# A change to a kernel

A Trainium2 kernel in raw Bass. Each change is traced through the code before it is run; then its result is given, and at the end why.

## The inputs

From the reference program:

~~~python
kernel_name = 'mk_conv_preact_d2_conv_nchw384_r2_940166'
~~~

The reference program's inputs, by name, type and shape:

~~~text
x: float32 [32, 192, 56, 56]
L0_conv_weight: float32 [192, 1, 31, 31]
L0_conv_bias_term: float32 [192]
L1_conv_weight_coord: float32 [1, 4, 2]
L1_conv_radius: float32 [1, 4, 1, 1]
L1_conv_weights: float32 [1, 192, 4]
~~~

## The kernel

This version passes the check below. Parts that the changes do not touch are left out, as marked.

~~~python
from contextlib import ExitStack
import concourse.bass as bass
from concourse import mybir
ALU = mybir.AluOpType
ACT = mybir.ActivationFunctionType
AX_X = mybir.AxisListType.X
F32 = mybir.dt.float32
F32R = mybir.dt.float32r
P = 128
B, C, H, W = 32, 192, 56, 56
GROUPS = 32
CG = C // GROUPS
BANDS = 4
HB = 16
HB_LAST = H - (BANDS - 1) * HB
RUN = HB * W
HALF = RUN // 2
HALVES = H * W // HALF
M = 2 * H
JW = W // 2
N = JW * B
BANK = 512
JH = JW // 2
WP = W + 2
JE = JH + 1
N_X = 2 * JE * B
N_OP = N_X + JE * B
CP = 96
CT = C // CP
K1, K2 = 31, 11
POINTS = 4
EPS = 1e-5
X_RING = 4
H_RING = 3
P_RING = 2
T_RING = 2
AHEAD = 2
FIRST, SECOND = 1, 2
PATTERN = ([(FIRST, 0), (FIRST, 1)] + [x for c in range(CG - 2) for x in ((SECOND, c), (FIRST, c + 2))]
           + [(SECOND, CG - 2), (SECOND, CG - 1)])
SLOTS = len(PATTERN)
FIRST_SLOTS = [s for s in range(SLOTS) if PATTERN[s][0] == FIRST]
SECOND_SLOTS = [s for s in range(SLOTS) if PATTERN[s][0] == SECOND]
NORM_STEPS = 24
class Filter:
    def __init__(self, K, first_pair):
        self.K = K
        self.pad = K // 2
        self.first_pair = first_pair
        self.offset = -1 - 2 * first_pair
        self.d0 = -((self.pad + self.offset + 1) // 2)
        self.D = (self.pad - self.offset + 1) // 2 - self.d0 + 1
        assert self.d0 % 2 == 0 and self.D % 2 == 0
        self.ms = range(self.d0 // 2, self.d0 // 2 + self.D // 2)
# ... lines 55 to 64 left out
        self.padded = self.L * self.period + self.margin * self.cell
    def taps(self, parity_in, parity_out):
        rest = parity_in - parity_out + self.offset + self.pad
        column = rest % 2
        return column, (column - rest) // 2 - self.d0, len(range(column, self.K, 2))
    def products(self):
        even, odd = (0, JE), (JE, JH)
        x0, x1 = (even, odd) if self.first_pair == 0 else (odd, even)
        return [
            (x0[0], 0, x0[1], JH + 1, [(m, 2 * m - self.d0) for m in self.ms]),
            (x1[0], self.first_pair, x1[1], JH, [(m, 2 * m + 1 - self.d0) for m in self.ms]),
            (2 * JE, -1, JE, JH, [(m, self.D + m - self.ms[0]) for m in self.ms]),
        ]
def slots(i):
    if isinstance(i, int) and i == 0:
        return FIRST_SLOTS
    if isinstance(i, int) and i == GROUPS:
        return SECOND_SLOTS
    return list(range(SLOTS))
def job(i, s):
    if isinstance(i, int) and i == 0:
        return FIRST_SLOTS.index(s)
    if isinstance(i, int) and i == GROUPS:
        return SLOTS * i - CG + SECOND_SLOTS.index(s)
    return i * SLOTS + (s - CG)
def channel(i, s):
    conv, c = PATTERN[s]
    return conv, (i if conv == FIRST else i - 1), c
def ring(i, s, size):
    return job(i if isinstance(i, int) else 1, s) % size
def later(i, s, k):
    here = slots(i)
    at = here.index(s) + k
    if at < len(here):
        return i, here[at]
    if isinstance(i, int) and i == GROUPS:
        return None
    return i + 1, slots(i + 1)[at - len(here)]
# ... lines 103 to 109 left out
MEASURED = {0: [0], 1: [1], 3: [2, 3], 5: [4, 5]}
NORM1_SLOT = FIRST_SLOTS[-1]
def norm2_slot(i):
    if isinstance(i, int) and i in (0, GROUPS):
        return None
    if isinstance(i, int) and i == GROUPS - 1:
        return SLOTS - AHEAD
    return SLOTS - 1
def norm2_ordinal(i):
    return 2 * GROUPS - 1 if isinstance(i, int) and i == GROUPS - 1 else i * 2 + 2
def positive(value):
    return not isinstance(value, int) or value > 0
def conv_norm_kernel(nc, x, weight1, bias, coord, radius, weight2, out):
    f1, f2 = Filter(K1, -1), Filter(K2, 0)
    with ExitStack() as ctx:
        def sb(name, shape, dt=F32):
            return ctx.enter_context(nc.sbuf_tensor(name, shape, dt))
        def sem(name):
            return ctx.enter_context(nc.semaphore(name))
        raw = sb("raw", [P, X_RING, CG * RUN])
        scratch = sb("scratch", [P, HB * WP])
        xt = sb("xt", [P, B + N_X])
        xs = sb("xs", [P, JE * B])
        x_hi = sb("x_hi", [P, H_RING, N_OP], F32R)
        x_lo = sb("x_lo", [P, H_RING, N_OP], F32R)
        p0 = sb("p0", [P, (JH + 1) * B])
        p1 = sb("p1", [P, JH * B])
        yt = sb("yt", [P, N])
        toep1 = sb("toep1", [P, T_RING, f1.block], F32R)
        toep2 = sb("toep2", [P, T_RING, f2.block], F32R)
        bias_all = sb("bias_all", [P, C])
        part1 = sb("part1", [P, 2, CG, 6])
        part2 = sb("part2", [P, 2, CG, 6])
        norm1 = sb("norm1", [P, 2])
        norm2 = sb("norm2", [P, 2])
# ... lines 145 to 147 left out
        small = sb("small", [B, 8])
# ... lines 149 to 157 left out
        acc = ctx.enter_context(nc.psum_tensor("acc", [P, P_RING, 3, BANK], F32))
        padded1 = nc.dram_tensor("padded1", [C, 2, f1.padded], F32)
        padded2 = nc.dram_tensor("padded2", [C, 2, f2.padded], F32)
        x_landed = sem("x_landed")
# ... lines 162 to 165 left out
        bufs_zeroed = sem("bufs_zeroed")
        area_zeroed = sem("area_zeroed")
        acc_zeroed = sem("acc_zeroed")
        last_band_zeroed = sem("last_band_zeroed")
        toep_zeroed = sem("toep_zeroed")
# ... lines 171 to 175 left out
        parts1_ready = sem("parts1_ready")
        parts2_ready = sem("parts2_ready")
        norm_chain = sem("norm_chain")
        var_ready = sem("var_ready")
        std_ready = sem("std_ready")
        xn_ready = sem("xn_ready")
        xt_ready = sem("xt_ready")
        xs_ready = sem("xs_ready")
        hi_ready = sem("hi_ready")
        lo_ready = sem("lo_ready")
        lo_sums_ready = sem("lo_sums_ready")
        conv_done = sem("conv_done")
        p01_done = sem("p01_done")
        p01_copied = sem("p01_copied")
        even_ready = sem("even_ready")
        odd_rest_ready = sem("odd_rest_ready")
        odd_ready = sem("odd_ready")
        y_ready = sem("y_ready")
        residual_added = sem("residual_added")
# ... lines 195 to 215 left out
        STAGES = [[(f1, 0, 0)], [(f1, 1, 0)], [(f2, 0, 0), (f2, 1, 2)]]
        LAID = [2 * sum(len(x) for x in STAGES[:k + 1]) for k in range(len(STAGES))]
        STORED = [2 + x for x in LAID]
        def x0_x1(tile):
            return tile.rearrange("p (j s b) -> p s j b", s=2, b=B)
        def apart(tile):
            return tile[:, 0:N_X].rearrange("p (s j b) -> p s j b", s=2, b=B)
        padded_image = scratch[:].rearrange("p (h w) -> p h w", w=WP)
        image = padded_image[:, :, 1:1 + W]
        def raw_rows(g, c):
            return raw_channel(g, c).rearrange("p (h w) -> p h w", w=W)
        def raw_channel(g, c):
            return raw[:, g % X_RING, c * RUN:(c + 1) * RUN]
        def band_rows(q):
            return HB if q < BANDS - 1 else HB_LAST
# ... lines 231 to 235 left out
        def blocks(tile):
            return tile.rearrange("p h (j e) -> p j h e", e=2)
# ... lines 238 to 299 left out
            def iteration(i):
                first = isinstance(i, int) and i == 0
                for s in slots(i):
                    n = job(i, s)
                    if positive(n):
                        sp.wait_ge(conv_done, n)
                        next_toeplitz(*earlier(i, s))
                    if first:
                        filters_and_first_loads(n)
                    if s == 1 and not (isinstance(i, int) and i < 2):
                        sp.wait_ge(residual_added, job(i, 0))
                        store(i - 2, CG // 2, CG)
                    if s == 4 and not (isinstance(i, int) and i + 2 >= GROUPS):
                        if positive(i - 1):
                            sp.wait_ge(out_stored, (i - 1) * (16 * BANDS * 2))
                        sp.wait_ge(x_landed, (i + 2) * (16 * BANDS))
                        load_x(i + 2)
                    if s == SECOND_SLOTS[CG // 2 - 1] + 2 and not first:
                        sp.wait_ge(residual_added, job(i, s - 2) + 1)
                        store(i - 1, 0, CG // 2)
# ... lines 320 to 332 left out
        def _(pool):
            def zero_last_band(g0, g1):
                missing = raw[B * (BANDS - 1):P, g0:g1].rearrange("p g (c n) -> p (g c) n", n=RUN)[:, :, HALF:RUN]
                nc.gpsimd.memset(missing, 0.0).then_inc(last_band_zeroed, 1)
            nc.gpsimd.memset(area[:, area_size // 2:], 0.0).then_inc(area_zeroed, 1)
            pool.wait_ge(area_zeroed, 1)
            nc.gpsimd.memset(toep1[:].bitcast(F32), 0.0).then_inc(toep_zeroed, 1)
            nc.gpsimd.memset(toep2[:].bitcast(F32), 0.0).then_inc(toep_zeroed, 1)
            pool.wait_ge(toep_zeroed, 2)
            zero_last_band(0, 1)
            pool.wait_ge(last_band_zeroed, 1)
            zero_last_band(1, X_RING)
            pool.wait_ge(last_band_zeroed, 2)
            def combine(i, s):
                n = job(i, s)
                pool.wait_ge(p01_copied, n * 2 + 2)
                if positive(n):
                    pool.wait_ge(y_ready, n)
                nc.gpsimd.tensor_tensor(x0_x1(yt[:])[:, 0], p0[:, 0:JH * B].rearrange("p (j b) -> p j b", b=B),
                                        p1[:].rearrange("p (j b) -> p j b", b=B), ALU.add).then_inc(even_ready, 1)
                pool.wait_ge(even_ready, n + 1)
                nc.gpsimd.tensor_tensor(p1[:], p0[:, B:(JH + 1) * B], p1[:], ALU.add).then_inc(odd_rest_ready, 1)
            def add_pairs(i, s):
                n = job(i, s)
                pool.wait_ge(xt_ready, n + 1)
                if positive(n):
                    pool.wait_ge(lo_sums_ready, n)
                start = B if PATTERN[s][0] == FIRST else 0
                pairs = x0_x1(xt[:, start:start + N_X])
                nc.gpsimd.tensor_tensor(xs[:].rearrange("p (j b) -> p j b", b=B), pairs[:, 0], pairs[:, 1], ALU.add
                                        ).then_inc(xs_ready, 1)
            def low_sums(i, s):
                n = job(i, s)
                h = ring(i, s, H_RING)
                pool.wait_ge(hi_ready, n * 2 + 2)
                nc.gpsimd.tensor_tensor(x_lo[:, h, N_X:N_OP], xs[:], x_hi[:, h, N_X:N_OP].bitcast(F32), ALU.subtract
                                        ).then_inc(lo_sums_ready, 1)
            for s in slots(0)[:AHEAD]:
                add_pairs(0, s)
                low_sums(0, s)
            def iteration(i):
                for s in slots(i):
                    combine(i, s)
                    after = later(i, s, AHEAD)
                    if after:
                        add_pairs(*after)
                        low_sums(*after)
            iteration(0)
            with pool.Fori(1, GROUPS - 1) as i:
                iteration(i)
            iteration(GROUPS - 1)
            iteration(GROUPS)
        @block.scalar
        def _(act):
            def high_part(i, s):
                n = job(i, s)
                act.wait_ge(xt_ready, n + 1)
                if positive(n - (H_RING - 1)):
                    act.wait_ge(conv_done, n - (H_RING - 1))
                h = ring(i, s, H_RING)
                nc.scalar.activation(apart(x_hi[:, h, :]), x0_x1(xt[:, B:B + N_X]), ACT.Copy).then_inc(hi_ready, 1)
                act.wait_ge(xs_ready, n + 1)
                nc.scalar.activation(x_hi[:, h, N_X:N_OP], xs[:], ACT.Copy).then_inc(hi_ready, 1)
            def copy_products(i, s):
                n = job(i, s)
                act.wait_ge(p01_done, n + 1)
                if positive(n):
                    act.wait_ge(odd_ready, n)
                acc_n = acc[:, ring(i, s, P_RING)]
                nc.scalar.activation(p0[:], acc_n[:, 0, 0:(JH + 1) * B], ACT.Copy).then_inc(p01_copied, 1)
                nc.scalar.activation(p1[:], acc_n[:, 1, 0:JH * B], ACT.Copy).then_inc(p01_copied, 1)
            def root(f):
                act.wait_ge(var_ready, f + 1)
                nc.scalar.activation(small[:, 5:6], small[:, 4:5], ACT.Sqrt).then_inc(std_ready, 1)
            def filters_high(k):
                done = LAID[k] - 2 * len(STAGES[k])
                if k > 0:
                    act.wait_ge(padded_stored, 16 * STORED[k - 1])
                else:
                    act.wait_ge(area_zeroed, 1)
                for f, t, place in STAGES[k]:
                    for e in range(2):
                        done += 1
                        act.wait_ge(taps_laid, done)
                        dst = padded_rows(f, place + e, 0).bitcast(F32R)
                        nc.scalar.activation(dst[:, :, :, 0:f.D], work(f, e), ACT.Copy).then_inc(w_hi_ready, 1)
                        nc.scalar.activation(dst[:, :, :, f.D:f.L], work_sums(f), ACT.Copy).then_inc(w_hi_ready, 1)
            filters_high(0)
            root(0)
            for s in slots(0)[:AHEAD]:
                high_part(0, s)
            def iteration(i):
                peeled = isinstance(i, int)
                for s in slots(i):
                    copy_products(i, s)
                    if s == NORM1_SLOT and not (peeled and (i == 0 or i >= GROUPS - 1)):
                        root(i * 2 + 1)
                    if s == norm2_slot(i):
                        root(norm2_ordinal(i))
                    after = later(i, s, AHEAD)
                    if after:
                        high_part(*after)
                    if peeled and i == 0:
                        k = job(i, s)
                        if k == CG - 1 - AHEAD:
                            root(1)
                        if k in (0, 2):
                            filters_high(k // 2 + 1)
                        if k == CG - 1:
                            root(2)
# ... lines 443 to 448 left out
        def _(dve):
            def normalisation(f, g, parts, parts_ready, norm):
                done = [0]
                def link(ins):
                    done[0] += 1
                    ins.then_inc(norm_chain, 1)
                def settle():
                    dve.wait_ge(norm_chain, f * NORM_STEPS + done[0])
                dve.wait_ge(parts_ready, (g + 1) * (2 * CG))
                nc.vector.memset(small[:, 1:2], 0.0)
                link(nc.vector.bn_aggr(agg[:, 0, :], parts[:, 0].rearrange("p c k -> p (c k)")))
# ... lines 460 to 490 left out
                for q in range(BANDS):
                    link(nc.vector.tensor_copy(norm[B * q:B * q + B, :], small[:, 6:8]))
                settle()
                assert done[0] == NORM_STEPS
            def statistics(parts, parts_ready, g, c):
                for k in range(2):
                    held = P if k == 0 else B * (BANDS - 1)
                    nc.vector.bn_stats(parts[0:held, k, c, :], raw_channel(g, c)[0:held, k * HALF:(k + 1) * HALF]
                                       ).then_inc(parts_ready, 1)
            def prepare(i, s):
                n = job(i, s)
                conv, g, c = channel(i, s)
                norm = norm1 if conv == FIRST else norm2
                if positive(n):
                    dve.wait_ge(xt_ready, n)
                if positive(n - AHEAD):
                    dve.wait_ge(residual_added, n - AHEAD)
                nc.vector.tensor_scalar(image, raw_rows(g, c), norm[:, 0:1], norm[:, 1:2],
                                        ALU.subtract, ALU.mult).then_inc(xn_ready, 1)
                dve.wait_ge(xn_ready, n + 1)
                if positive(n):
                    dve.wait_ge(lo_ready, n)
                    dve.wait_ge(xs_ready, n)
                nc.vector.transpose(xt[:, B:B + (JW + 1) * B].rearrange("p (j b) -> p j b", b=B),
                                    blocks(padded_image)[:, :, ::-1, :]).then_inc(xt_ready, 1)
            def low_part(i, s):
                n = job(i, s)
                h = ring(i, s, H_RING)
                dve.wait_ge(hi_ready, n * 2 + 1)
                nc.vector.tensor_tensor(apart(x_lo[:, h, :]), x0_x1(xt[:, B:B + N_X]),
                                        apart(x_hi[:, h, :].bitcast(F32)), ALU.subtract).then_inc(lo_ready, 1)
            def bring_back(i, s, prepared):
                n = job(i, s)
                dve.wait_ge(conv_done, n + 1)
                dve.wait_ge(odd_rest_ready, n + 1)
                nc.vector.tensor_tensor(x0_x1(yt[:])[:, 1],
                                        acc[:, ring(i, s, P_RING), 2, 0:JH * B].rearrange("p (j b) -> p j b", b=B),
                                        p1[:].rearrange("p (j b) -> p j b", b=B), ALU.subtract).then_inc(odd_ready, 1)
                dve.wait_ge(odd_ready, n + 1)
                dve.wait_ge(xt_ready, prepared)
                if positive(n):
                    dve.wait_ge(residual_added, n)
                nc.vector.transpose(blocks(image), yt[:].rearrange("p (j b) -> p j b", b=B)).then_inc(y_ready, 1)
            def add_residual(i, s):
                n = job(i, s)
                conv, g, c = channel(i, s)
                dve.wait_ge(y_ready, n + 1)
                if conv == FIRST:
                    nc.vector.scalar_tensor_tensor(raw_rows(g, c), image, bias_all[:, bass.ds(g * CG + c, 1)],
                                                   raw_rows(g, c), ALU.add, ALU.add).then_inc(residual_added, 1)
                else:
                    nc.vector.tensor_tensor(raw_rows(g, c), image, raw_rows(g, c), ALU.add
                                            ).then_inc(residual_added, 1)
            nc.vector.memset(area[:, 0:area_size // 2], 0.0).then_inc(bufs_zeroed, 1)
            nc.vector.memset(spare[:, work_start:work_start + 2 * work_size], 0.0).then_inc(bufs_zeroed, 1)
            nc.vector.memset(xt[:, 0:B], 0.0).then_inc(bufs_zeroed, 1)
            nc.vector.memset(xt[:, N_X:], 0.0).then_inc(bufs_zeroed, 1)
            nc.vector.memset(padded_image[:, :, ::WP - 1], 0.0).then_inc(bufs_zeroed, 1)
            dve.wait_ge(bufs_zeroed, 5)
            steps = [0]
            def step(ins):
                steps[0] += 1
                ins.then_inc(taps_chain, 1)
                dve.wait_ge(taps_chain, steps[0])
            def taps_11x11():
                for k in range(K2):
# ... lines 557 to 605 left out
            filters_low(0)
            nc.vector.memset(acc[B * (BANDS - 1):P], 0.0).then_inc(acc_zeroed, 1)
            dve.wait_ge(x_landed, 16 * BANDS)
            for c in range(CG):
                statistics(part1, parts1_ready, 0, c)
            normalisation(0, 0, part1, parts1_ready, norm1)
            dve.wait_ge(last_band_zeroed, 1)
            for s in slots(0)[:AHEAD]:
                prepare(0, s)
                low_part(0, s)
            taps_11x11()
            def iteration(i):
                peeled = isinstance(i, int)
                for s in slots(i):
                    conv, g, c = channel(i, s)
                    after = later(i, s, AHEAD)
                    measure_next = not (peeled and (i == 0 or i >= GROUPS - 1))
                    if s == 0 and measure_next:
                        dve.wait_ge(x_landed, (i + 2) * (16 * BANDS))
                    if s == norm2_slot(i):
                        normalisation(norm2_ordinal(i), i, part2, parts2_ready, norm2)
                    if after:
                        prepare(*after)
                    if measure_next:
                        for c1 in MEASURED.get(s, []):
                            statistics(part1, parts1_ready, i + 1, c1)
                        if s == NORM1_SLOT:
                            normalisation(i * 2 + 1, i + 1, part1, parts1_ready, norm1)
                    n = job(i, s)
                    bring_back(i, s, min(n + 1 + AHEAD, SLOTS * GROUPS) if isinstance(n, int) else n + (1 + AHEAD))
                    if after:
                        low_part(*after)
                    add_residual(i, s)
                    if conv == FIRST:
                        dve.wait_ge(residual_added, job(i, s) + 1)
                        nc.vector.memset(wait_carrier[:], 0.0)
                        statistics(part2, parts2_ready, i, c)
                    if peeled and n == CG - 1 - AHEAD:
                        dve.wait_ge(last_band_zeroed, 2)
                        dve.wait_ge(x_landed, 16 * BANDS * 2)
                        for c1 in range(CG):
                            statistics(part1, parts1_ready, 1, c1)
                        normalisation(1, 1, part1, parts1_ready, norm1)
                    if peeled and n in (0, 2):
                        filters_low(n // 2 + 1)
                if peeled and i == 0:
                    normalisation(2, 0, part2, parts2_ready, norm2)
# ... lines 653 to 658 left out
        def _(pe):
            pe.wait_ge(acc_zeroed, 1)
            def toeplitz(toep, f, place, part, k):
                return bass.AP(toep, place * f.block + k * f.slab + part, [[T_RING * f.block, P], [2, M]])
            def convolve(i, s, f, toep, place):
                h, p = ring(i, s, H_RING), ring(i, s, P_RING)
                for bank, (start, j_in, n_in, n_out, matrices) in enumerate(f.products()):
                    if bank == 2:
                        pe.wait_ge(lo_sums_ready, job(i, s) + 1)
                    matrices = sorted(matrices, key=lambda x: abs(x[0]))
                    for m, k in matrices:
                        j0, j1 = max(0, j_in - m), min(n_out, j_in + n_in - m)
                        dst = acc[0:M, p, bank, j0 * B:j1 * B]
                        cols = slice((start + j0 + m - j_in) * B, (start + j1 + m - j_in) * B)
                        for part, src in ((0, x_hi), (0, x_lo), (1, x_hi)):
                            last = nc.tensor.matmul(dst, toeplitz(toep, f, place, part, k), src[:, h, cols],
                                                    start=(m == 0 and part == 0 and src is x_hi),
                                                    stop=(m == matrices[-1][0] and part == 1), skip_group_check=True)
                    if bank == 1:
                        last.then_inc(p01_done, 1)
                return last
            def iteration(i):
                for s in slots(i):
                    n = job(i, s)
                    pe.wait_ge(lo_ready, n + 1)
                    if positive(n + 1 - P_RING):
                        pe.wait_ge(odd_ready, n + 1 - P_RING)
                    conv, g, c = channel(i, s)
                    f, toep, landed = (f1, toep1, toep1_landed) if conv == FIRST else (f2, toep2, toep2_landed)
                    pe.wait_ge(landed[c % T_RING], g * (16 * 2 * BANDS * CG // T_RING) + 16 * 2 * BANDS * (c // T_RING + 1))
                    last = convolve(i, s, f, toep, c % T_RING)
                    last.then_inc(conv_done, 1)
            iteration(0)
            with pe.Fori(1, GROUPS - 1) as i:
                iteration(i)
            iteration(GROUPS - 1)
            iteration(GROUPS)
_INS = ["x", "L0_conv_weight", "L0_conv_bias_term", "L1_conv_weight_coord", "L1_conv_radius", "L1_conv_weights"]
def kernel(**inputs):
# ... lines 698 to 702 left out
    for name in _INS:
        a = _np.ascontiguousarray(inputs[name])
        arrays[f"in_{name}_dram"] = a
        args.append(nc.dram_tensor(f"in_{name}_dram", a.shape, mybir.dt.from_np(a.dtype), kind="ExternalInput").ap())
    out = nc.dram_tensor("out_0_dram", (B, C, H, W), F32, kind="ExternalOutput").ap()
# ... lines 708 to 711 left out
~~~

## The check

Each version is built for the chip and then run in the instruction-level simulator with its race detector on. The run must end, and the outputs must be finite and agree with the reference within bounds. A version can fail by a data race, a semaphore race, a deadlock, NaN or inf, wrong values, a read of memory that it has not written, or a refusal by the build. The simulator fills memory that was never written with NaN and refuses most reads of bytes that still belong to an earlier tile.

## Change 1, to the kernel above

~~~diff
--- before.py
+++ after.py
@@ -23,8 +23,9 @@
 JH = JW // 2
 WP = W + 2
 JE = JH + 1
-N_X = 2 * JE * B
-N_OP = N_X + JE * B
+N_D = JE * B
+N_T = (2 * JE + 1) * B
+N_OP = 3 * N_D
 CP = 96
 CT = C // CP
 K1, K2 = 31, 11
@@ -34,6 +35,7 @@
 H_RING = 3
 P_RING = 2
 T_RING = 2
+I_RING = 2
 AHEAD = 2
 FIRST, SECOND = 1, 2
 PATTERN = ([(FIRST, 0), (FIRST, 1)] + [x for c in range(CG - 2) for x in ((SECOND, c), (FIRST, c + 2))]
@@ -41,7 +43,7 @@
 SLOTS = len(PATTERN)
 FIRST_SLOTS = [s for s in range(SLOTS) if PATTERN[s][0] == FIRST]
 SECOND_SLOTS = [s for s in range(SLOTS) if PATTERN[s][0] == SECOND]
-NORM_STEPS = 24
+NORM_STEPS = 25
 class Filter:
     def __init__(self, K, first_pair):
         self.K = K
@@ -68,12 +70,15 @@
         column = rest % 2
         return column, (column - rest) // 2 - self.d0, len(range(column, self.K, 2))
     def products(self):
-        even, odd = (0, JE), (JE, JH)
-        x0, x1 = (even, odd) if self.first_pair == 0 else (odd, even)
+        if self.first_pair == 0:
+            b, d1, d3 = (-1, JH), (-1, JE), (0, JE)
+        else:
+            b, d1, d3 = (-3, JE), (-3, JE), (-3, JE)
+        taps = range(self.D // 2)
         return [
-            (x0[0], 0, x0[1], JH + 1, [(m, 2 * m - self.d0) for m in self.ms]),
-            (x1[0], self.first_pair, x1[1], JH, [(m, 2 * m + 1 - self.d0) for m in self.ms]),
-            (2 * JE, -1, JE, JH, [(m, self.D + m - self.ms[0]) for m in self.ms]),
+            (0, *b, [(m, self.D + m) for m in taps]),
+            (JE, *d1, [(m, 2 * m) for m in taps]),
+            (2 * JE, *d3, [(m, 2 * m + 1) for m in taps]),
         ]
 def slots(i):
     if isinstance(i, int) and i == 0:
@@ -108,13 +113,17 @@
         return None
     return i - 1, slots(i - 1)[-1]
 MEASURED = {0: [0], 1: [1], 3: [2, 3], 5: [4, 5]}
-NORM1_SLOT = FIRST_SLOTS[-1]
-def norm2_slot(i):
-    if isinstance(i, int) and i in (0, GROUPS):
-        return None
-    if isinstance(i, int) and i == GROUPS - 1:
-        return SLOTS - AHEAD
-    return SLOTS - 1
+NORM1_SLOT = 7
+NORM2_SLOT = 10
+LAST_FIRST = FIRST_SLOTS[-1]
+def early_norm2(i):
+    return isinstance(i, int) and i in (0, GROUPS - 1)
+def late_norm2(i):
+    return not (isinstance(i, int) and i in (0, GROUPS - 1, GROUPS))
+def norm_ordinal(conv, g):
+    if conv == FIRST:
+        return 0 if isinstance(g, int) and g == 0 else g * 2 - 1
+    return norm2_ordinal(g)
 def norm2_ordinal(i):
     return 2 * GROUPS - 1 if isinstance(i, int) and i == GROUPS - 1 else i * 2 + 2
 def positive(value):
@@ -127,13 +136,12 @@
         def sem(name):
             return ctx.enter_context(nc.semaphore(name))
         raw = sb("raw", [P, X_RING, CG * RUN])
-        scratch = sb("scratch", [P, HB * WP])
-        xt = sb("xt", [P, B + N_X])
-        xs = sb("xs", [P, JE * B])
+        images = sb("images", [P, I_RING, HB * WP])
+        xt = sb("xt", [P, N_T])
+        xd = sb("xd", [P, 2 * N_D])
         x_hi = sb("x_hi", [P, H_RING, N_OP], F32R)
         x_lo = sb("x_lo", [P, H_RING, N_OP], F32R)
-        p0 = sb("p0", [P, (JH + 1) * B])
-        p1 = sb("p1", [P, JH * B])
+        p2 = sb("p2", [P, JH * B])
         yt = sb("yt", [P, N])
         toep1 = sb("toep1", [P, T_RING, f1.block], F32R)
         toep2 = sb("toep2", [P, T_RING, f2.block], F32R)
@@ -156,6 +164,7 @@
         hat = sb("hat", [CP, K2 * K2])
         taps2 = sb("taps2", [CP, CT, K2 * K2])
         acc = ctx.enter_context(nc.psum_tensor("acc", [P, P_RING, 3, BANK], F32))
+        y_image = ctx.enter_context(nc.psum_tensor("y_image", [P, 2 * BANK], F32))
         padded1 = nc.dram_tensor("padded1", [C, 2, f1.padded], F32)
         padded2 = nc.dram_tensor("padded2", [C, 2, f2.padded], F32)
         x_landed = sem("x_landed")
@@ -180,17 +189,18 @@
         std_ready = sem("std_ready")
         xn_ready = sem("xn_ready")
         xt_ready = sem("xt_ready")
-        xs_ready = sem("xs_ready")
-        hi_ready = sem("hi_ready")
-        lo_ready = sem("lo_ready")
-        lo_sums_ready = sem("lo_sums_ready")
+        xd_ready = sem("xd_ready")
+        hi_b_ready = sem("hi_b_ready")
+        hi_d_ready = sem("hi_d_ready")
+        lo_b_ready = sem("lo_b_ready")
+        lo_d_ready = sem("lo_d_ready")
+        p2_done = sem("p2_done")
+        p1_done = sem("p1_done")
         conv_done = sem("conv_done")
-        p01_done = sem("p01_done")
-        p01_copied = sem("p01_copied")
+        p2_copied = sem("p2_copied")
         even_ready = sem("even_ready")
-        odd_rest_ready = sem("odd_rest_ready")
         odd_ready = sem("odd_ready")
-        y_ready = sem("y_ready")
+        image_ready = sem("image_ready")
         residual_added = sem("residual_added")
         out_stored = sem("out_stored")
         x_dram = x.rearrange("b (g c) h w -> b g c (h w)", c=CG)
@@ -218,10 +228,18 @@
         STORED = [2 + x for x in LAID]
         def x0_x1(tile):
             return tile.rearrange("p (j s b) -> p s j b", s=2, b=B)
-        def apart(tile):
-            return tile[:, 0:N_X].rearrange("p (s j b) -> p s j b", s=2, b=B)
-        padded_image = scratch[:].rearrange("p (h w) -> p h w", w=WP)
-        image = padded_image[:, :, 1:1 + W]
+        def pairs(tile):
+            return tile.rearrange("p (j b) -> p j b", b=B)
+        def image(k):
+            return images[:, k, :].rearrange("p (h w) -> p h w", w=WP)
+        def even_pairs(first, count):
+            return xt[:, 2 * first * B:(2 * first + 2 * count - 1) * B].rearrange(
+                "p (j b) -> p j b", b=B)[:, ::2]
+        def odd_pairs(first, count):
+            return xt[:, (2 * first + 1) * B:(2 * first + 2 * count) * B].rearrange(
+                "p (j b) -> p j b", b=B)[:, ::2]
+        def middle(s):
+            return (odd_pairs(0, JE), JE) if PATTERN[s][0] == FIRST else (even_pairs(1, JH), JH)
         def raw_rows(g, c):
             return raw_channel(g, c).rearrange("p (h w) -> p h w", w=W)
         def raw_channel(g, c):
@@ -343,40 +361,25 @@
             pool.wait_ge(last_band_zeroed, 1)
             zero_last_band(1, X_RING)
             pool.wait_ge(last_band_zeroed, 2)
-            def combine(i, s):
-                n = job(i, s)
-                pool.wait_ge(p01_copied, n * 2 + 2)
-                if positive(n):
-                    pool.wait_ge(y_ready, n)
-                nc.gpsimd.tensor_tensor(x0_x1(yt[:])[:, 0], p0[:, 0:JH * B].rearrange("p (j b) -> p j b", b=B),
-                                        p1[:].rearrange("p (j b) -> p j b", b=B), ALU.add).then_inc(even_ready, 1)
-                pool.wait_ge(even_ready, n + 1)
-                nc.gpsimd.tensor_tensor(p1[:], p0[:, B:(JH + 1) * B], p1[:], ALU.add).then_inc(odd_rest_ready, 1)
-            def add_pairs(i, s):
+            def differences(i, s):
                 n = job(i, s)
                 pool.wait_ge(xt_ready, n + 1)
                 if positive(n):
-                    pool.wait_ge(lo_sums_ready, n)
-                start = B if PATTERN[s][0] == FIRST else 0
-                pairs = x0_x1(xt[:, start:start + N_X])
-                nc.gpsimd.tensor_tensor(xs[:].rearrange("p (j b) -> p j b", b=B), pairs[:, 0], pairs[:, 1], ALU.add
-                                        ).then_inc(xs_ready, 1)
-            def low_sums(i, s):
-                n = job(i, s)
-                h = ring(i, s, H_RING)
-                pool.wait_ge(hi_ready, n * 2 + 2)
-                nc.gpsimd.tensor_tensor(x_lo[:, h, N_X:N_OP], xs[:], x_hi[:, h, N_X:N_OP].bitcast(F32), ALU.subtract
-                                        ).then_inc(lo_sums_ready, 1)
+                    pool.wait_ge(lo_d_ready, n)
+                d1, d3 = pairs(xd[:, 0:N_D]), pairs(xd[:, N_D:2 * N_D])
+                if PATTERN[s][0] == FIRST:
+                    nc.gpsimd.tensor_tensor(d1, even_pairs(0, JE), odd_pairs(0, JE), ALU.subtract).then_inc(xd_ready, 1)
+                    nc.gpsimd.tensor_tensor(d3, even_pairs(1, JE), odd_pairs(0, JE), ALU.subtract).then_inc(xd_ready, 1)
+                else:
+                    nc.gpsimd.tensor_tensor(d1, odd_pairs(0, JE), even_pairs(1, JE), ALU.subtract).then_inc(xd_ready, 1)
+                    nc.gpsimd.tensor_tensor(d3, odd_pairs(0, JE), even_pairs(0, JE), ALU.subtract).then_inc(xd_ready, 1)
             for s in slots(0)[:AHEAD]:
-                add_pairs(0, s)
-                low_sums(0, s)
+                differences(0, s)
             def iteration(i):
                 for s in slots(i):
-                    combine(i, s)
                     after = later(i, s, AHEAD)
                     if after:
-                        add_pairs(*after)
-                        low_sums(*after)
+                        differences(*after)
             iteration(0)
             with pool.Fori(1, GROUPS - 1) as i:
                 iteration(i)
@@ -384,23 +387,34 @@
             iteration(GROUPS)
         @block.scalar
         def _(act):
-            def high_part(i, s):
+            def normalise(i, s):
+                n = job(i, s)
+                conv, g, c = channel(i, s)
+                norm = norm1 if conv == FIRST else norm2
+                if c == 0:
+                    act.wait_ge(norm_chain, (norm_ordinal(conv, g) + 1) * NORM_STEPS)
+                if positive(n - 1):
+                    act.wait_ge(xt_ready, n - 1)
+                nc.scalar.activation(image(ring(i, s, I_RING))[:, :, 1:1 + W], raw_rows(g, c), ACT.Identity,
+                                     bias=norm[:, 0:1], scale=norm[:, 1:2]).then_inc(xn_ready, 1)
+            def high_b(i, s):
                 n = job(i, s)
                 act.wait_ge(xt_ready, n + 1)
                 if positive(n - (H_RING - 1)):
                     act.wait_ge(conv_done, n - (H_RING - 1))
-                h = ring(i, s, H_RING)
-                nc.scalar.activation(apart(x_hi[:, h, :]), x0_x1(xt[:, B:B + N_X]), ACT.Copy).then_inc(hi_ready, 1)
-                act.wait_ge(xs_ready, n + 1)
-                nc.scalar.activation(x_hi[:, h, N_X:N_OP], xs[:], ACT.Copy).then_inc(hi_ready, 1)
-            def copy_products(i, s):
-                n = job(i, s)
-                act.wait_ge(p01_done, n + 1)
+                source, held = middle(s)
+                nc.scalar.activation(pairs(x_hi[:, ring(i, s, H_RING), 0:held * B]), source, ACT.Copy
+                                     ).then_inc(hi_b_ready, 1)
+            def high_d(i, s):
+                n = job(i, s)
+                act.wait_ge(xd_ready, n * 2 + 2)
+                nc.scalar.activation(x_hi[:, ring(i, s, H_RING), N_D:N_OP], xd[:], ACT.Copy).then_inc(hi_d_ready, 1)
+            def copy_p2(i, s):
+                n = job(i, s)
+                act.wait_ge(p2_done, n + 1)
                 if positive(n):
                     act.wait_ge(odd_ready, n)
-                acc_n = acc[:, ring(i, s, P_RING)]
-                nc.scalar.activation(p0[:], acc_n[:, 0, 0:(JH + 1) * B], ACT.Copy).then_inc(p01_copied, 1)
-                nc.scalar.activation(p1[:], acc_n[:, 1, 0:JH * B], ACT.Copy).then_inc(p01_copied, 1)
+                nc.scalar.activation(p2[:], acc[:, ring(i, s, P_RING), 0, 0:JH * B], ACT.Copy).then_inc(p2_copied, 1)
             def root(f):
                 act.wait_ge(var_ready, f + 1)
                 nc.scalar.activation(small[:, 5:6], small[:, 4:5], ACT.Sqrt).then_inc(std_ready, 1)
@@ -419,27 +433,33 @@
                         nc.scalar.activation(dst[:, :, :, f.D:f.L], work_sums(f), ACT.Copy).then_inc(w_hi_ready, 1)
             filters_high(0)
             root(0)
+            act.wait_ge(last_band_zeroed, 1)
             for s in slots(0)[:AHEAD]:
-                high_part(0, s)
+                normalise(0, s)
+                high_b(0, s)
+                high_d(0, s)
+            normalise(*later(0, 0, AHEAD))
             def iteration(i):
                 peeled = isinstance(i, int)
                 for s in slots(i):
-                    copy_products(i, s)
+                    after, then = later(i, s, AHEAD), later(i, s, AHEAD + 1)
+                    if after:
+                        high_b(*after)
                     if s == NORM1_SLOT and not (peeled and (i == 0 or i >= GROUPS - 1)):
                         root(i * 2 + 1)
-                    if s == norm2_slot(i):
+                    if s == NORM2_SLOT and late_norm2(i):
                         root(norm2_ordinal(i))
-                    after = later(i, s, AHEAD)
+                    copy_p2(i, s)
                     if after:
-                        high_part(*after)
-                    if peeled and i == 0:
-                        k = job(i, s)
-                        if k == CG - 1 - AHEAD:
-                            root(1)
-                        if k in (0, 2):
-                            filters_high(k // 2 + 1)
-                        if k == CG - 1:
-                            root(2)
+                        high_d(*after)
+                    if peeled and i == 0 and job(i, s) == CG - 1 - AHEAD:
+                        root(1)
+                    if s == LAST_FIRST and early_norm2(i):
+                        root(norm2_ordinal(i))
+                    if then:
+                        normalise(*then)
+                    if peeled and i == 0 and job(i, s) in (0, 2):
+                        filters_high(job(i, s) // 2 + 1)
             iteration(0)
             with act.Fori(1, GROUPS - 1) as i:
                 iteration(i)
@@ -447,13 +467,15 @@
             iteration(GROUPS)
         @block.vector
         def _(dve):
-            def normalisation(f, g, parts, parts_ready, norm):
+            def normalisation(f, g, parts, parts_ready, norm, normalised=None):
                 done = [0]
                 def link(ins):
                     done[0] += 1
                     ins.then_inc(norm_chain, 1)
                 def settle():
                     dve.wait_ge(norm_chain, f * NORM_STEPS + done[0])
+                if normalised is not None:
+                    dve.wait_ge(xn_ready, normalised)
                 dve.wait_ge(parts_ready, (g + 1) * (2 * CG))
                 nc.vector.memset(small[:, 1:2], 0.0)
                 link(nc.vector.bn_aggr(agg[:, 0, :], parts[:, 0].rearrange("p c k -> p (c k)")))
@@ -487,6 +509,8 @@
                 link(nc.vector.tensor_scalar(small[:, 0:1], small[:, 3:4], -0.5, 1.5, ALU.mult, ALU.add))
                 settle()
                 link(nc.vector.tensor_tensor(small[:, 7:8], small[:, 7:8], small[:, 0:1], ALU.mult))
+                settle()
+                link(nc.vector.scalar_tensor_tensor(small[:, 6:7], small[:, 6:7], -1.0, small[:, 7:8], ALU.mult, ALU.mult))
                 settle()
                 for q in range(BANDS):
                     link(nc.vector.tensor_copy(norm[B * q:B * q + B, :], small[:, 6:8]))
@@ -497,56 +521,72 @@
                     held = P if k == 0 else B * (BANDS - 1)
                     nc.vector.bn_stats(parts[0:held, k, c, :], raw_channel(g, c)[0:held, k * HALF:(k + 1) * HALF]
                                        ).then_inc(parts_ready, 1)
-            def prepare(i, s):
-                n = job(i, s)
-                conv, g, c = channel(i, s)
-                norm = norm1 if conv == FIRST else norm2
-                if positive(n):
-                    dve.wait_ge(xt_ready, n)
-                if positive(n - AHEAD):
-                    dve.wait_ge(residual_added, n - AHEAD)
-                nc.vector.tensor_scalar(image, raw_rows(g, c), norm[:, 0:1], norm[:, 1:2],
-                                        ALU.subtract, ALU.mult).then_inc(xn_ready, 1)
+            def transpose_in(i, s):
+                n = job(i, s)
                 dve.wait_ge(xn_ready, n + 1)
                 if positive(n):
-                    dve.wait_ge(lo_ready, n)
-                    dve.wait_ge(xs_ready, n)
-                nc.vector.transpose(xt[:, B:B + (JW + 1) * B].rearrange("p (j b) -> p j b", b=B),
-                                    blocks(padded_image)[:, :, ::-1, :]).then_inc(xt_ready, 1)
-            def low_part(i, s):
+                    dve.wait_ge(lo_b_ready, n)
+                    dve.wait_ge(xd_ready, n * 2)
+                nc.vector.transpose(pairs(xt[:, B:B + (JW + 1) * B]),
+                                    blocks(image(ring(i, s, I_RING)))[:, :, ::-1, :]).then_inc(xt_ready, 1)
+            def low_b(i, s):
                 n = job(i, s)
                 h = ring(i, s, H_RING)
-                dve.wait_ge(hi_ready, n * 2 + 1)
-                nc.vector.tensor_tensor(apart(x_lo[:, h, :]), x0_x1(xt[:, B:B + N_X]),
-                                        apart(x_hi[:, h, :].bitcast(F32)), ALU.subtract).then_inc(lo_ready, 1)
-            def bring_back(i, s, prepared):
-                n = job(i, s)
-                dve.wait_ge(conv_done, n + 1)
-                dve.wait_ge(odd_rest_ready, n + 1)
-                nc.vector.tensor_tensor(x0_x1(yt[:])[:, 1],
-                                        acc[:, ring(i, s, P_RING), 2, 0:JH * B].rearrange("p (j b) -> p j b", b=B),
-                                        p1[:].rearrange("p (j b) -> p j b", b=B), ALU.subtract).then_inc(odd_ready, 1)
+                source, held = middle(s)
+                dve.wait_ge(hi_b_ready, n + 1)
+                nc.vector.tensor_tensor(pairs(x_lo[:, h, 0:held * B]), source,
+                                        pairs(x_hi[:, h, 0:held * B].bitcast(F32)), ALU.subtract).then_inc(lo_b_ready, 1)
+            def low_d(i, s):
+                n = job(i, s)
+                h = ring(i, s, H_RING)
+                dve.wait_ge(hi_d_ready, n + 1)
+                nc.vector.tensor_tensor(x_lo[:, h, N_D:N_OP], xd[:], x_hi[:, h, N_D:N_OP].bitcast(F32), ALU.subtract
+                                        ).then_inc(lo_d_ready, 1)
+            def outer(i, s, parity, bank, ready):
+                conv, g, c = channel(i, s)
+                y = pairs(yt[:])[:, parity::2]
+                product = pairs(acc[:, ring(i, s, P_RING), bank, 0:JH * B])
+                if conv == FIRST:
+                    nc.vector.scalar_tensor_tensor(y, product, bias_all[:, bass.ds(g * CG + c, 1)], pairs(p2[:]),
+                                                   ALU.add, ALU.add).then_inc(ready, 1)
+                else:
+                    nc.vector.tensor_tensor(y, product, pairs(p2[:]), ALU.add).then_inc(ready, 1)
+            def even_outputs(i, s):
+                n = job(i, s)
+                dve.wait_ge(p1_done, n + 1)
+                dve.wait_ge(p2_copied, n + 1)
+                if positive(n):
+                    dve.wait_ge(image_ready, n)
+                outer(i, s, 0, 1, even_ready)
+            def odd_outputs(i, s):
+                dve.wait_ge(conv_done, job(i, s) + 1)
+                outer(i, s, 1, 2, odd_ready)
+            def transpose_out(i, s):
+                n = job(i, s)
+                dve.wait_ge(even_ready, n + 1)
                 dve.wait_ge(odd_ready, n + 1)
-                dve.wait_ge(xt_ready, prepared)
                 if positive(n):
                     dve.wait_ge(residual_added, n)
-                nc.vector.transpose(blocks(image), yt[:].rearrange("p (j b) -> p j b", b=B)).then_inc(y_ready, 1)
+                nc.vector.transpose(pairs(y_image[:, 0:N]), pairs(yt[:])).then_inc(image_ready, 1)
             def add_residual(i, s):
                 n = job(i, s)
                 conv, g, c = channel(i, s)
-                dve.wait_ge(y_ready, n + 1)
-                if conv == FIRST:
-                    nc.vector.scalar_tensor_tensor(raw_rows(g, c), image, bias_all[:, bass.ds(g * CG + c, 1)],
-                                                   raw_rows(g, c), ALU.add, ALU.add).then_inc(residual_added, 1)
-                else:
-                    nc.vector.tensor_tensor(raw_rows(g, c), image, raw_rows(g, c), ALU.add
-                                            ).then_inc(residual_added, 1)
+                dve.wait_ge(image_ready, n + 1)
+                rows = raw_rows(g, c).rearrange("p h (j e) -> p h j e", e=2)
+                nc.vector.tensor_tensor(rows, y_image[:, 0:N].rearrange("p (j h e) -> p h j e", h=HB, e=2), rows, ALU.add
+                                        ).then_inc(residual_added, 1)
+            def statistics2(i, s):
+                dve.wait_ge(residual_added, job(i, s) + 1)
+                nc.vector.memset(wait_carrier[:], 0.0)
+                conv, g, c = channel(i, s)
+                statistics(part2, parts2_ready, g, c)
             nc.vector.memset(area[:, 0:area_size // 2], 0.0).then_inc(bufs_zeroed, 1)
             nc.vector.memset(spare[:, work_start:work_start + 2 * work_size], 0.0).then_inc(bufs_zeroed, 1)
             nc.vector.memset(xt[:, 0:B], 0.0).then_inc(bufs_zeroed, 1)
-            nc.vector.memset(xt[:, N_X:], 0.0).then_inc(bufs_zeroed, 1)
-            nc.vector.memset(padded_image[:, :, ::WP - 1], 0.0).then_inc(bufs_zeroed, 1)
-            dve.wait_ge(bufs_zeroed, 5)
+            nc.vector.memset(xt[:, N_T - B:], 0.0).then_inc(bufs_zeroed, 1)
+            for k in range(I_RING):
+                nc.vector.memset(image(k)[:, :, ::WP - 1], 0.0).then_inc(bufs_zeroed, 1)
+            dve.wait_ge(bufs_zeroed, 4 + I_RING)
             steps = [0]
             def step(ins):
                 steps[0] += 1
@@ -611,45 +651,50 @@
             normalisation(0, 0, part1, parts1_ready, norm1)
             dve.wait_ge(last_band_zeroed, 1)
             for s in slots(0)[:AHEAD]:
-                prepare(0, s)
-                low_part(0, s)
+                transpose_in(0, s)
+                low_b(0, s)
+                low_d(0, s)
             taps_11x11()
             def iteration(i):
                 peeled = isinstance(i, int)
                 for s in slots(i):
                     conv, g, c = channel(i, s)
-                    after = later(i, s, AHEAD)
+                    n = job(i, s)
+                    after, before = later(i, s, AHEAD), earlier(i, s)
                     measure_next = not (peeled and (i == 0 or i >= GROUPS - 1))
-                    if s == 0 and measure_next:
-                        dve.wait_ge(x_landed, (i + 2) * (16 * BANDS))
-                    if s == norm2_slot(i):
-                        normalisation(norm2_ordinal(i), i, part2, parts2_ready, norm2)
                     if after:
-                        prepare(*after)
+                        transpose_in(*after)
+                    if before and PATTERN[before[1]][0] == FIRST and not (early_norm2(before[0]) and before[1] == LAST_FIRST):
+                        statistics2(*before)
                     if measure_next:
+                        if s == 0:
+                            dve.wait_ge(x_landed, (i + 2) * (16 * BANDS))
                         for c1 in MEASURED.get(s, []):
                             statistics(part1, parts1_ready, i + 1, c1)
                         if s == NORM1_SLOT:
-                            normalisation(i * 2 + 1, i + 1, part1, parts1_ready, norm1)
-                    n = job(i, s)
-                    bring_back(i, s, min(n + 1 + AHEAD, SLOTS * GROUPS) if isinstance(n, int) else n + (1 + AHEAD))
+                            normalisation(i * 2 + 1, i + 1, part1, parts1_ready, norm1, job(i, LAST_FIRST) + 1)
+                    if s == NORM2_SLOT and late_norm2(i):
+                        normalisation(norm2_ordinal(i), i, part2, parts2_ready, norm2, job(i, SLOTS - 1) + 1)
+                    even_outputs(i, s)
                     if after:
-                        low_part(*after)
+                        low_b(*after)
+                    odd_outputs(i, s)
+                    transpose_out(i, s)
+                    if after:
+                        low_d(*after)
                     add_residual(i, s)
-                    if conv == FIRST:
-                        dve.wait_ge(residual_added, job(i, s) + 1)
-                        nc.vector.memset(wait_carrier[:], 0.0)
-                        statistics(part2, parts2_ready, i, c)
-                    if peeled and n == CG - 1 - AHEAD:
+                    if peeled and i == 0 and n == CG - 1 - AHEAD:
                         dve.wait_ge(last_band_zeroed, 2)
                         dve.wait_ge(x_landed, 16 * BANDS * 2)
                         for c1 in range(CG):
                             statistics(part1, parts1_ready, 1, c1)
-                        normalisation(1, 1, part1, parts1_ready, norm1)
-                    if peeled and n in (0, 2):
+                        normalisation(1, 1, part1, parts1_ready, norm1, job(0, LAST_FIRST) + 1)
+                    if s == LAST_FIRST and early_norm2(i):
+                        statistics2(i, s)
+                        normalisation(norm2_ordinal(i), i, part2, parts2_ready, norm2,
+                                      None if i == 0 else job(i, SLOTS - 1) + 1)
+                    if peeled and i == 0 and n in (0, 2):
                         filters_low(n // 2 + 1)
-                if peeled and i == 0:
-                    normalisation(2, 0, part2, parts2_ready, norm2)
             iteration(0)
             with dve.Fori(1, GROUPS - 1) as i:
                 iteration(i)
@@ -661,33 +706,33 @@
             def toeplitz(toep, f, place, part, k):
                 return bass.AP(toep, place * f.block + k * f.slab + part, [[T_RING * f.block, P], [2, M]])
             def convolve(i, s, f, toep, place):
-                h, p = ring(i, s, H_RING), ring(i, s, P_RING)
-                for bank, (start, j_in, n_in, n_out, matrices) in enumerate(f.products()):
-                    if bank == 2:
-                        pe.wait_ge(lo_sums_ready, job(i, s) + 1)
-                    matrices = sorted(matrices, key=lambda x: abs(x[0]))
+                n, h, p = job(i, s), ring(i, s, H_RING), ring(i, s, P_RING)
+                done = (p2_done, p1_done, conv_done)
+                for bank, (start, shift, held, matrices) in enumerate(f.products()):
+                    if bank == 1:
+                        pe.wait_ge(lo_d_ready, n + 1)
+                    def outputs(m):
+                        return max(0, -(m + shift)), min(JH, held - (m + shift))
+                    matrices = sorted(matrices, key=lambda x: outputs(x[0])[0] - outputs(x[0])[1])
                     for m, k in matrices:
-                        j0, j1 = max(0, j_in - m), min(n_out, j_in + n_in - m)
+                        j0, j1 = outputs(m)
                         dst = acc[0:M, p, bank, j0 * B:j1 * B]
-                        cols = slice((start + j0 + m - j_in) * B, (start + j1 + m - j_in) * B)
+                        cols = slice((start + j0 + m + shift) * B, (start + j1 + m + shift) * B)
                         for part, src in ((0, x_hi), (0, x_lo), (1, x_hi)):
                             last = nc.tensor.matmul(dst, toeplitz(toep, f, place, part, k), src[:, h, cols],
-                                                    start=(m == 0 and part == 0 and src is x_hi),
+                                                    start=(m == matrices[0][0] and part == 0 and src is x_hi),
                                                     stop=(m == matrices[-1][0] and part == 1), skip_group_check=True)
-                    if bank == 1:
-                        last.then_inc(p01_done, 1)
-                return last
+                    last.then_inc(done[bank], 1)
             def iteration(i):
                 for s in slots(i):
                     n = job(i, s)
-                    pe.wait_ge(lo_ready, n + 1)
+                    pe.wait_ge(lo_b_ready, n + 1)
                     if positive(n + 1 - P_RING):
                         pe.wait_ge(odd_ready, n + 1 - P_RING)
                     conv, g, c = channel(i, s)
                     f, toep, landed = (f1, toep1, toep1_landed) if conv == FIRST else (f2, toep2, toep2_landed)
                     pe.wait_ge(landed[c % T_RING], g * (16 * 2 * BANDS * CG // T_RING) + 16 * 2 * BANDS * (c // T_RING + 1))
-                    last = convolve(i, s, f, toep, c % T_RING)
-                    last.then_inc(conv_done, 1)
+                    convolve(i, s, f, toep, c % T_RING)
             iteration(0)
             with pe.Fori(1, GROUPS - 1) as i:
                 iteration(i)
~~~

### Trace

1. The diff in order.
- Constants: N_D = 15·32 = 480, N_T = 992, N_OP = 1440 (unchanged), I_RING = 2, NORM_STEPS 25.
- `products()`: new slabs, shifts and held counts.
- NORM1_SLOT 7, NORM2_SLOT 10, early and late norm2, `norm_ordinal`.
- SBUF: `images`, `xd`, `p2` replace `scratch`, `xs`, `p0`, `p1`. PSUM gains `y_image` [P, 1024].
- Semaphores renamed and split (xd, hi_b/hi_d, lo_b/lo_d, p2/p1/conv, image).
- Pool: only `differences`. ACT: normalises, splits hi, copies one bank.
- DVE: negated mean product, transposes, low parts, `outer`, PSUM transpose, deferred `statistics2`.
- PE: three banks, three done semaphores, new `start` rule.

2. Space. `acc` takes 2·3 = 6 banks and `y_image` 2, so all 8 banks are used and none is exceeded. SBUF words: old 928+992+480+480+448 = 3328; new 1856+992+960+448 = 4256. Growth is 3712 bytes. Block sizes and some tensors are left out, so no total can be formed.

3. Is the algebra right for FIRST? f1 has d0 = -8, D = 16, so m' = m+4. The old even output is the sum of Te·xt[2(j+m)+2] + To·xt[2(j+m)+3]; the odd one is shifted by one block. New bank 0 reads xt[2k+1] with k = j+m'-3 = j+m+1, which is xt[2(j+m)+3], against Te+To (slab D+m'). Bank 1 adds Te·(xt[2k]-xt[2k+1]), giving the even output. Bank 2 adds To·(xt[2k+2]-xt[2k+1]), giving Te·x3 + To·x4, the odd output. k = -1 or 15 touches only zero or absent blocks. The values agree.

4. And SECOND? f2 has d0 = -2, D = 6, m' = m+1. The middle is xt[2k+2], k = j+m, held 14; k = 14 would be zero block 30. Bank 1: Te·(xt[2k+1]-xt[2k+2]) at k = j+m. Bank 2: To·(xt[2k+1]-xt[2k]) with shift 0, k = j+m+1, is x3-x2. Both outputs match the old ones.

5. Slices. `even_pairs(1, 15)` spans blocks 2..30 of 31; `odd_pairs(0, 15)` spans 1..29. Blocks 0 and 30 are zeroed by the xt memsets, 1..29 by the transpose. SECOND leaves x_hi columns 448..479 unwritten for that job, but `held` = 14 stops the matmul at 448.

6. Does the first matmul cover the whole output? The sort key is minus the width. FIRST: m' = 3 gives (0, 14). SECOND: bank 0 and bank 1 m' = 1 give (0, 14), bank 2 m' = 0 gives (0, 14). `start` is on that one only, so the PSUM page's clearing over bank × quadrants happens once, before any partial sum. Rows 112..127 hold the `acc_zeroed` memset.

7. Who orders the acc banks? ACT reads bank 0 after p2_done, DVE bank 1 after p1_done, bank 2 after conv_done. PE job n waits `odd_ready, n - 1`, so odd(n-2) is complete; even(n-2) precedes it on the strict FIFO DVE and waited p2_copied. PE in bank 2 while ACT reads bank 0 uses different banks. Only DVE touches y_image, so no collision arises.

8. Operand rules. `outer` has one PSUM tensor plus p2 in SBUF; the residual has y_image plus raw. The PSUM page allows one PSUM tensor input and 4-byte writes. The transpose writes 28 fp32 blocks; the bank edge falls at block 16. Pool touches SBUF only. Layout (j h e) read as h j e matches rows h (j e).

9. Buffer reuse. yt: even(n) waits image_ready n. y_image: transpose_out waits residual_added n. p2: copy waits odd_ready n. images: normalise(n) waits xt_ready n-1, so transpose n-2 has read that slot. xt: transpose_in waits lo_b n (which followed hi_b) and xd 2n. xd: Pool waits lo_d n, which followed hi_d n. x_hi and x_lo: high_b waits conv_done n-2, so job n-3 left ring slot n%3.

10. Does normalise read finished raw and norm? Only c == 0 waits on norm_chain; later channels follow on the same ACT queue. Norm2 of g completes after parts2, which follow every FIRST residual of g, so SECOND reads finished raw. Ordinals: FIRST g = 0, 1, 2, 31 → 0, 1, 3, 61; SECOND g = 0, 1, 30, 31 → 2, 4, 62, 63. DVE issues 0, 1, 2, 3, 4, …, 61, 62, 63. They match. The printed chain gains one `link`, 24+1 = 25; the rest of the chain is left out.

11. The formula: small 6 becomes -mean·rstd, used as bias with scale rstd, equal to (x-mean)·rstd. The four norm copies come after a `settle`.

12. Deadlock, iteration 0. ACT preamble normalises jobs 0, 1, 2; job 2 waits xt_ready 1. At k = 0, 1, 2 it normalises 3, 4, 5. DVE at job 3 waits xn_ready 6 in normalisation(1): already issued. ACT root(1) precedes normalise(6), which needs chain 50. At k = 5, root(2) precedes normalise(8), which needs 75. The order holds.

13. A middle trip. Slot 7: DVE norm1 waits xn of slot 9, issued by ACT at slot 6; ACT root stands before copy_p2(7), DVE's norm before even_outputs(7). F0 of i+1 is normalised at slot 9. Slot 10: norm2 waits xn of slot 11, issued at slot 8; statistics2 of slot 9 comes just before it. S0 is normalised at slot 11, after it.

14. The end. Iteration 31, slot 9: statistics2, then norm 63, which waits xn_ready 378, issued at slot 8; ACT root precedes normalise(32, 2). Slot 10 skips the duplicate statistics. Six statistics2 per group come out in every case, also across 0→1, where symbolic `earlier` names SECOND slot 11.

15. Within a slot: high_b(n+2) needs only conv_done n; low_b follows it; high_d needs Pool's differences, which need lo_d of n+1, issued one slot before; low_d(n+2) comes after odd_outputs(n), whose lo_d(n) came two slots earlier. No cycle.

16. Initialisation: the borders of both images are memset, and `bufs_zeroed` gets 4+2 increments for the wait on 6. The bias load wait is left out. ACT waits last_band_zeroed 1; group 1 is covered through norm 1, which waited 2.

17. Weighing: no fault is met. The riskiest new access is ACT reading norm1/norm2 and raw with a wait only at c == 0. It is closed by `act.wait_ge(norm_chain, ...)` going in, and by DVE's `dve.wait_ge(xn_ready, normalised)` before the overwrite. The residual risk is the unseen SBUF total. The forecast is a pass.

Verdict before the run: it passes the check (chance of passing: 85 in 100).

### Result

The version passed the check. It also gave the right result on a Trainium2 chip.

## Why change 1 passed

A near version failed with a data race:

~~~text
RaceCondition: Single-core race (core 0)
READ(raw) without proper synchronization with prior op WRITE(raw) which is Pool instruction #8, but this READ is only synchronized with Pool instructions through #5.
Prior Instruction I-1186 :  PL Memset wait:S[toep_zeroed]>=2 out=[dt.float32@raw_set+2064832:[[21504, 32], [896, 6], [1, 448]]] mode=Const constant=0  update:S[last_band_zeroed]++1
[cut]
~~~

From that version to this one:

~~~diff
--- before.py
+++ after.py
@@ -434,4 +434,5 @@
             filters_high(0)
             root(0)
+            act.wait_ge(last_band_zeroed, 1)
             for s in slots(0)[:AHEAD]:
                 normalise(0, s)
@@ -474,8 +475,8 @@
                 def settle():
                     dve.wait_ge(norm_chain, f * NORM_STEPS + done[0])
+                if normalised is not None:
+                    dve.wait_ge(xn_ready, normalised)
                 dve.wait_ge(parts_ready, (g + 1) * (2 * CG))
                 nc.vector.memset(small[:, 1:2], 0.0)
-                if normalised is not None:
-                    dve.wait_ge(xn_ready, normalised)
                 link(nc.vector.bn_aggr(agg[:, 0, :], parts[:, 0].rearrange("p c k -> p (c k)")))
                 link(nc.vector.bn_aggr(agg[0:B * (BANDS - 1), 1, :],
~~~

The change moves the normalising read of `raw` from DVE to ACT. `raw_rows(g, c)` covers all 128 partitions. In partitions 96 to 127, Pool zeroes the second 448 elements of each channel.

The passing kernel had `dve.wait_ge(last_band_zeroed, 1)` before its first `prepare`. That wait on DVE does not order ACT.

Nor does ACT's `norm_chain` wait for group 0. `normalisation(0, ...)` stands before DVE's wait on `last_band_zeroed`, and `bn_stats` reads only 96 partitions in the second half. Its chain can therefore finish with the memset still open.

ACT's own `act.wait_ge(last_band_zeroed, 1)` closes this. Groups 1 to 3 are zeroed by the second memset. They are covered through normalisation 1, which follows `dve.wait_ge(last_band_zeroed, 2)`.

The near version lacks the ACT line. The other hunk only moves DVE's `xn_ready` wait ahead of the `parts_ready` wait and a memset of `small`; it gives ACT no order after Pool. The message names the Pool memset with shape 32 × 6 × 448 and update `last_band_zeroed`, which is `zero_last_band(0, 1)`, and a READ of `raw`. The reader is not printed; it is likely the first `normalise`. The sync "through #5" likely came from `area_zeroed`.

The deciding rule comes from code and message: the reading engine must be ordered after the Pool write. The skill's overview agrees that engines synchronize only through semaphores.

The trace in hindsight. Step 16 decided it, with "ACT waits last_band_zeroed 1; group 1 is covered through norm 1, which waited 2".

Step 17 is false where it says of norm and raw that the risk "is closed by `act.wait_ge(norm_chain, ...)` going in". For group 0's last band that wait gives no order after Pool's memset; the near version had it and raced. The separate `last_band_zeroed` wait does.

The slot, ordinal and space-growth numbers recount correctly. The pass settles the SBUF total left open in step 2, and the left-out parts of the chain (steps 10 and 11) and the bias load wait (step 16) as far as the check sees. Step 14 leaned on a partly left-out `earlier`. Step 15 is inexact where it says that `high_b(n+2)` needs only `conv_done` n: the code also waits on `xt_ready`. DVE issues that transpose at the start of the same slot, before its waits on job n's products, so the finding of no cycle stands.

To carry over. When a read of a buffer moves to another engine, list every writer of its bytes, one-time memsets included. Then find the wait on the new engine that covers each one, checking that any indirect chain starts after that writer was waited for.
